# Transposed adjacency tile evacuated once from PSUM and split from SBUF, with the vector engine's per-step work reordered

A Trainium2 kernel in raw Bass, reviewed for correctness before it was run.

## The reference

~~~python
import numpy as np
import jax
import jax.numpy as jnp
def _softmax(x, axis=-1):
    return jax.nn.softmax(x, axis=axis)
def _gelu(x):
    return jax.nn.gelu(x, approximate=True)
def _silu(x):
    return jax.nn.silu(x)
def _sigmoid(x):
    return jax.nn.sigmoid(x)
def _layernorm(x, axis=-1, eps=1e-05):
    m = jnp.mean(x, axis=axis, keepdims=True)
    v = jnp.var(x, axis=axis, keepdims=True)
    return (x - m) / jnp.sqrt(v + eps)
def _scatter_add(tgt, idx, src, axis=0):
    return tgt.at[idx].add(src)
def _segment_sum(src, seg, n):
    return jax.ops.segment_sum(src, seg, n)
kernel_name = 'mk_adj_preln_d2_adj_r2_410171'
def setup_inputs(seed: int=0):
    np.random.seed(seed)
    _w = jnp.asarray
    def _rec_inputs():
        import jax
        import jax.numpy as jnp
        _gk = jax.random.key(seed)
        x = -0.0003929 + 0.9999 * jax.random.normal(jax.random.fold_in(_gk, 1), (8, 1024, 256), jnp.float32)
        _a = jax.random.bernoulli(jax.random.fold_in(_gk, 2), 0.00195312, (8, 1024, 1024))
        _a = jnp.logical_or(_a, jnp.swapaxes(_a, -1, -2))
        _a = jnp.logical_or(_a, jnp.eye(1024, dtype=bool))
        _af = _a.astype(jnp.float32)
        _af = _af * jax.random.uniform(jax.random.fold_in(_gk, 3), (8, 1024, 1024), jnp.float32, 0.05, 1)
        adj = _af
        return (x, adj)
    x, adj = _rec_inputs()
    def _L0_gnn_setup():
        import jax, jax.numpy as jnp
        import numpy as np
        B, N, C_IN, C_OUT = (8, 2048, 256, 256)
        key = jax.random.key(seed)
        k1, k2, k3, k4 = jax.random.split(key, 4)
        node_features = jax.random.normal(k1, (B, N, C_IN), dtype=jnp.float32)
        adj_matrix = jax.random.uniform(k2, (B, N, N), dtype=jnp.float32)
        W = jax.random.normal(k3, (C_IN, C_OUT), dtype=jnp.float32) / np.sqrt(C_IN)
        b = jax.random.normal(k4, (C_OUT,), dtype=jnp.float32) * 0.01
        return {'node_features': node_features, 'adj_matrix': adj_matrix, 'W': W, 'b': b}
    _L0_gnn_all = _L0_gnn_setup()
    _L0_gnn_in = {k: v for k, v in _L0_gnn_all.items() if k in ('W', 'b')}
    del _L0_gnn_all
    def _L1_gnn_setup():
        import jax, jax.numpy as jnp
        import numpy as np
        B, N, D = (8, 1024, 256)
        key = jax.random.key(seed)
        ks = jax.random.split(key, 8)
        scale = 0.5 / np.sqrt(D)
        x = jax.random.normal(ks[0], (B, N, D), dtype=jnp.float32)
        adj = jax.random.uniform(ks[1], (B, N, N), dtype=jnp.float32)
        Wq_w = jax.random.normal(ks[2], (D, D), dtype=jnp.float32) * scale
        Wk_w = jax.random.normal(ks[3], (D, D), dtype=jnp.float32) * scale
        Wv_w = jax.random.normal(ks[4], (D, D), dtype=jnp.float32) * scale
        Wq_b = jnp.zeros((D,), dtype=jnp.float32)
        Wk_b = jnp.zeros((D,), dtype=jnp.float32)
        Wv_b = jnp.zeros((D,), dtype=jnp.float32)
        return {'x': x, 'adj': adj, 'Wq_w': Wq_w, 'Wq_b': Wq_b, 'Wk_w': Wk_w, 'Wk_b': Wk_b, 'Wv_w': Wv_w, 'Wv_b': Wv_b}
    _L1_gnn_all = _L1_gnn_setup()
    _L1_gnn_in = {k: v for k, v in _L1_gnn_all.items() if k in ('Wq_w', 'Wq_b', 'Wk_w', 'Wk_b', 'Wv_w', 'Wv_b')}
    del _L1_gnn_all
    return {'x': x, 'adj': adj, 'L0_gnn_W': _L0_gnn_in['W'], 'L0_gnn_b': _L0_gnn_in['b'], 'L1_gnn_Wq_w': _L1_gnn_in['Wq_w'], 'L1_gnn_Wq_b': _L1_gnn_in['Wq_b'], 'L1_gnn_Wk_w': _L1_gnn_in['Wk_w'], 'L1_gnn_Wk_b': _L1_gnn_in['Wk_b'], 'L1_gnn_Wv_w': _L1_gnn_in['Wv_w'], 'L1_gnn_Wv_b': _L1_gnn_in['Wv_b']}
def reference(x, adj, L0_gnn_W, L0_gnn_b, L1_gnn_Wq_w, L1_gnn_Wq_b, L1_gnn_Wk_w, L1_gnn_Wk_b, L1_gnn_Wv_w, L1_gnn_Wv_b):
    import jax
    import jax.numpy as jnp
    def _L0_gnn_ref(node_features, adj_matrix, W, b):
        import jax, jax.numpy as jnp
        import numpy as np
        B, N, C_IN, C_OUT = (8, 2048, 256, 256)
        num_neighbours = adj_matrix.sum(axis=-1, keepdims=True)
        h = jnp.einsum('bni,io->bno', node_features, W) + b
        h = jnp.einsum('bnm,bmo->bno', adj_matrix, h)
        return h / num_neighbours
    def _L1_gnn_ref(x, adj, Wq_w, Wq_b, Wk_w, Wk_b, Wv_w, Wv_b):
        import jax, jax.numpy as jnp
        import numpy as np
        B, N, D = (8, 1024, 256)
        query = jnp.einsum('bnd,od->bno', x, Wq_w) + Wq_b
        keyt = jnp.einsum('bnd,od->bno', x, Wk_w) + Wk_b
        value = jnp.einsum('bnd,od->bno', x, Wv_w) + Wv_b
        weight = jnp.einsum('bqd,bkd->bqk', query, keyt)
        weight = adj * jnp.exp(weight)
        weight = weight / jnp.sum(weight, axis=2, keepdims=True)
        return jnp.einsum('bqk,bkd->bqd', weight, value)
    h = jnp.maximum(_layernorm(x, axis=-1), 0.0)
    x = x + _L0_gnn_ref(h, adj, L0_gnn_W, L0_gnn_b)
    h = jnp.maximum(_layernorm(x, axis=-1), 0.0)
    x = x + _L1_gnn_ref(h, adj, L1_gnn_Wq_w, L1_gnn_Wq_b, L1_gnn_Wk_w, L1_gnn_Wk_b, L1_gnn_Wv_w, L1_gnn_Wv_b)
    return x
_drawn_inputs = setup_inputs
def setup_inputs(seed=0):
    import zlib
    import numpy as np
    out = dict(_drawn_inputs(seed))
    spreads = {'L1_gnn_Wq_b': (0.0, 0.1), 'L1_gnn_Wk_b': (0.0, 0.8), 'L1_gnn_Wv_b': (0.0, 0.1)}
    factors = {'L0_gnn_b': 6.888}
    for name, (base, spread) in spreads.items():
        noise = np.random.default_rng([zlib.crc32(name.encode()), seed]).standard_normal(out[name].shape)
        drawn = base * np.exp(spread * noise) if base else spread * noise
        out[name] = jnp.asarray(drawn.astype(out[name].dtype))
    for name, factor in factors.items():
        out[name] = (out[name] * factor).astype(out[name].dtype)
    return out
~~~

## The kernel before

This version passed the check below.

~~~python
import concourse.bass as bass
from concourse import mybir
from contextlib import ExitStack
F32 = mybir.dt.float32
F32R = mybir.dt.float32r
ALU = mybir.AluOpType
ACT = mybir.ActivationFunctionType
AX = mybir.AxisListType
P = 128
EPS = 1e-5
def build(nc, x, adj, w0, b0, wq, bq, wk, bk, wv, bv, out):
    B, N, C = x.shape
    CH = C // P
    Q = 512
    NC = N // Q
    KT = N // P
    QT = Q // P
    TILES = NC * KT
    MH = N // Q
    VW = C + 2
    assert (CH, NC, KT, QT, TILES, MH) == (2, 2, 8, 4, 16, 2)
    LOOPS = B - 2
    adj_v = adj.rearrange("b (c r p) (h m) -> b c h p r m", c=NC, p=P, h=MH)
    x_v = x.rearrange("b (r p) d -> b p r d", p=P)
    out_v = out.rearrange("b (c r p) d -> b c p r d", c=NC, p=P)
    with ExitStack() as ctx:
        def sb(name, shape, dt=F32):
            return ctx.enter_context(nc.sbuf_tensor(name, shape, dt))
        def ps(name, shape):
            return ctx.enter_context(nc.psum_tensor(name, shape, F32))
        def sem(name):
            return ctx.enter_context(nc.semaphore(name))
        rows = sb("rows", [P, MH, QT, Q])
        a_t = sb("a_t", [P, NC, KT, Q])
        a_hi = sb("a_hi", [P, 2, Q], F32R)
        a_lo = sb("a_lo", [P, 2, Q], F32R)
        x_in = sb("x_in", [P, KT, C])
        xb = sb("xb", [P, KT, C])
        hf = sb("hf", [P, 2, C])
        h0_hi = sb("h0_hi", [P, KT, C], F32R)
        h0_lo = sb("h0_lo", [P, KT, C], F32R)
        g_hi = sb("g_hi", [P, CH, Q], F32R)
        g_lo = sb("g_lo", [P, CH, Q], F32R)
        scrap = sb("scrap", [P, Q])
        rsum = sb("rsum", [P, MH, QT])
        rsum2 = sb("rsum2", [P, QT])
        rinv0 = sb("rinv0", [P, QT])
        x1 = sb("x1", [P, KT, C])
        h1 = sb("h1", [P, QT, C])
        ht_hi = sb("ht_hi", [P, CH, N], F32R)
        ht_lo = sb("ht_lo", [P, CH, N], F32R)
        z_hi = sb("z_hi", [P, CH, N], F32R)
        z_lo = sb("z_lo", [P, CH, N], F32R)
        v_hi = sb("v_hi", [P, KT, VW], F32R)
        v_lo = sb("v_lo", [P, KT, C], F32R)
        gk = sb("gk", [P, KT])
        pf = sb("pf", [P, Q])
        p_hi = sb("p_hi", [P, 2, Q], F32R)
        p_lo = sb("p_lo", [P, 2, Q], F32R)
        rinv1 = sb("rinv1", [P, QT])
        o_sb = sb("o_sb", [P, QT, C])
        st0 = sb("st0", [P, QT, 6])
        mv0 = sb("mv0", [P, NC, QT, 2])
        ve0 = sb("ve0", [P, NC, QT])
        nm0 = sb("nm0", [P, NC, QT])
        rstd0 = sb("rstd0", [P, NC, QT])
        nmr0 = sb("nmr0", [P, NC, QT])
        st1 = sb("st1", [P, 2, 6])
        mv1 = sb("mv1", [P, 2, 2, 2])
        ve1 = sb("ve1", [P, 2, 2])
        nm1 = sb("nm1", [P, 2, 2])
        rstd1 = sb("rstd1", [P, 2, 2])
        nmr1 = sb("nmr1", [P, 2, 2])
        ident = sb("ident", [P, P])
        ones = sb("ones", [P, P])
        mhalf = sb("mhalf", [P, QT])
        w_hi = sb("w_hi", [P, CH, C], F32R)
        w_lo = sb("w_lo", [P, CH, C], F32R)
        m_hi = sb("m_hi", [P, CH, C], F32R)
        m_lo = sb("m_lo", [P, CH, C], F32R)
        wv_hi = sb("wv_hi", [P, CH, VW], F32R)
        wv_lo = sb("wv_lo", [P, CH, VW], F32R)
        b0_all = sb("b0_all", [P, C])
        bv_all = sb("bv_all", [P, C])
        bqk = sb("bqk", [P, 2, CH])
        bprod = sb("bprod", [P, CH])
        bz = sb("bz", [P, CH])
        s0 = sb("s0", [P, 1])
        w_f = x1[:, 0:CH, :]
        wq_f = x1[:, CH:2 * CH, :]
        wk_f = x1[:, 2 * CH:3 * CH, :]
        wv_f = x1[:, 3 * CH:4 * CH, :]
        bank_t = ps("bank_t", [P, Q])
        bank_s = ps("bank_s", [P, Q])
        agg = ps("agg", [P, CH, Q])
        att = ps("att", [P, QT, Q])
        rows_in = [sem(f"rows_in{h}") for h in range(MH)]
        x_got = sem("x_got")
        weights_in = sem("weights_in")
        biases_in = sem("biases_in")
        stored = sem("stored")
        ident_zero = sem("ident_zero")
        ident_ready = sem("ident_ready")
        bprod_ready = sem("bprod_ready")
        setup_pe = sem("setup_pe")
        setup_dve = sem("setup_dve")
        weights_ready = sem("weights_ready")
        tr_done = sem("tr_done")
        ah_done = sem("ah_done")
        y_done = sem("y_done")
        ht_done = sem("ht_done")
        z_done = sem("z_done")
        v_done = sem("v_done")
        s_done = sem("s_done")
        pv_done = sem("pv_done")
        a_hi_ready = sem("a_hi_ready")
        a_t_ready = sem("a_t_ready")
        rsum_ready = sem("rsum_ready")
        exp_ready = sem("exp_ready")
        g_hi_ready = sem("g_hi_ready")
        ht_hi_ready = sem("ht_hi_ready")
        z_hi_ready = sem("z_hi_ready")
        v_hi_ready = sem("v_hi_ready")
        hf_ready = sem("hf_ready")
        h1_ready = sem("h1_ready")
        a_lo_ready = sem("a_lo_ready")
        p_ready = sem("p_ready")
        p_hi_ready = sem("p_hi_ready")
        p_lo_ready = sem("p_lo_ready")
        g_lo_ready = sem("g_lo_ready")
        rsum2_ready = sem("rsum2_ready")
        rinv0_ready = sem("rinv0_ready")
        ht_lo_ready = sem("ht_lo_ready")
        z_lo_ready = sem("z_lo_ready")
        v_lo_ready = sem("v_lo_ready")
        gk_ready = sem("gk_ready")
        h0_hi_ready = sem("h0_hi_ready")
        h0_ready = sem("h0_ready")
        x1_ready = sem("x1_ready")
        x1_tile = sem("x1_tile")
        bn0 = sem("bn0")
        mv0_ready = sem("mv0_ready")
        st0_ready = sem("st0_ready")
        bn1 = sem("bn1")
        mv1_ready = sem("mv1_ready")
        st1_ready = sem("st1_ready")
        rinv1_ready = sem("rinv1_ready")
        out_ready = sem("out_ready")
        pow0 = sem("pow0")
        ln0_ready = sem("ln0_ready")
        pow1 = sem("pow1")
        ln1_ready = sem("ln1_ready")
        xb_ready = sem("xb_ready")
        x1b_ready = sem("x1b_ready")
        def nth(per, batch, n, by=1):
            value = (batch * per + (n + 1)) * by
            return max(value, 0) if isinstance(value, int) else value
        def turns(eng, step, setup):
            setup()
            for s in range(TILES):
                step(-1, s, False, True, True, False)
            step(0, 0, True, True, True, False)
            with eng.Fori(0, LOOPS) as i:
                for s in range(1, TILES):
                    step(i, s, True, True, True, True)
                step(i + 1, 0, True, True, True, True)
            for s in range(1, TILES):
                step(B - 2, s, True, True, False, True)
            step(B - 1, 0, True, False, False, True)
            for s in range(1, TILES):
                step(B - 1, s, True, False, False, True)
            step(B, 0, False, False, False, True)
        def norm_steps(i, s, layer1, layer0):
            if s in (1, 2) and layer1:
                return i, 1, s - 1
            if s in (9, 10) and layer0:
                return i + 1, 0, s - 9
            return None
        def relu_steps(i, s, layer1, layer0):
            return norm_steps(i, s - 1, layer1, layer0)
        def prep_steps(i, s, layer1, layer0):
            if s == 4 and layer1:
                return i, 1
            if s == 12 and layer0:
                return i + 1, 0
            return None
        def h0_steps(i, s, layer0, after):
            if 10 <= s and after:
                return i + 2, s - 10
            if s < 2 and layer0:
                return i + 1, 6 + s
            return None
        block = ctx.enter_context(nc.Block())
        @block.sync
        def _(sp):
            def load_rows(a, c, h):
                sp.dma_start(rows[:, h], adj_v[a, c, h]).then_inc(rows_in[h], 16)
            def load_x(a):
                sp.dma_start(x_in[:, :, :], x_v[a]).then_inc(x_got, 16)
            def setup():
                load_x(0)
                load_rows(0, 0, 0)
                load_rows(0, 0, 1)
            def step(i, s, layer1, layer0, after, before):
                b, a = i, i + 1
                c, t = s // KT, s % KT
                if s == 4 and after:
                    sp.wait_ge(xb_ready, nth(NC, a, 1))
                    sp.wait_ge(hf_ready, nth(KT, a, KT - 1))
                    load_x(a + 1)
                if t in (3, 7) and (layer0 if c == 0 else after):
                    sp.wait_ge(tr_done, nth(TILES, a, s))
                    sp.wait_ge(rsum_ready, nth(TILES, a, s))
                    load_rows(a + c, 1 - c, t // QT)
                if t == 0 and (before if c == 0 else layer1):
                    ob = b - 1 if c == 0 else b
                    sp.wait_ge(out_ready, nth(NC, ob, 1 - c))
                    sp.dma_start(out_v[ob, 1 - c], o_sb[:, :, :]).then_inc(stored, 16)
            turns(sp, step, setup)
            sp.wait_ge(stored, nth(NC, B - 1, NC - 1, 16))
        @block.gpsimd
        def _(pool):
            def add_b0(a, c):
                pool.wait_ge(x_got, nth(1, a, 0, 16))
                pool.wait_ge(x1_ready, nth(4, a - 1, 2 * c + 1))
                pool.tensor_tensor(xb[:, QT * c:QT * c + QT], x_in[:, QT * c:QT * c + QT],
                                   b0_all[:, None, :].to_broadcast([P, QT, C]),
                                   ALU.add).then_inc(xb_ready, 1)
            def rstd_x(a, c):
                pool.wait_ge(st0_ready, nth(NC, a, c))
                pool.wait_ge(hf_ready, nth(KT, a - 1, QT * c + QT - 1))
                pool.tensor_tensor(rstd0[:, c], ve0[:, c], mhalf[:, 0:QT], ALU.pow).then_inc(pow0, 1)
                pool.wait_ge(pow0, nth(NC, a, c))
                pool.tensor_tensor(nmr0[:, c], nm0[:, c], rstd0[:, c], ALU.mult).then_inc(ln0_ready, 1)
            def setup():
                pool.memset(ident[:, :], 0.0).then_inc(ident_zero, 1)
                pool.memset(mhalf[:, :], -0.5)
                pool.wait_ge(ident_zero, 1)
                pool.affine_select(out=ident[:, :], in_=ident[:, :], compare_op=ALU.not_equal,
                                   fill=1.0, base=0, pattern=[[-1, P]],
                                   channel_multiplier=1).then_inc(ident_ready, 1)
                pool.wait_ge(ident_ready, 1)
                rstd_x(0, 0)
                rstd_x(0, 1)
                pool.wait_ge(biases_in, 4 * 16)
                add_b0(0, 0)
            def step(i, s, layer1, layer0, after, before):
                a = i + 1
                ready = relu_steps(i, s - 1, layer1, layer0)
                if ready:
                    n, c, pair = ready
                    r = QT * c + 2 * pair
                    pool.wait_ge(h1_ready, nth(KT, n, r + 1))
                    pool.tensor_tensor(x1[:, r:r + 2], x1[:, r:r + 2],
                                       bv_all[:, None, :].to_broadcast([P, 2, C]),
                                       ALU.add).then_inc(x1b_ready, 1)
                if s == 3 and layer0:
                    add_b0(a, 1)
                if s == 11 and after:
                    add_b0(a + 1, 0)
                if s == 6 and after:
                    rstd_x(a + 1, 0)
                if s == 13 and after:
                    rstd_x(a + 1, 1)
                norm = norm_steps(i, s, layer1, layer0)
                if norm:
                    n, c, pair = norm
                    pool.wait_ge(st1_ready, nth(4, n, 2 * c + pair))
                    pool.tensor_tensor(rstd1[:, pair], ve1[:, pair], mhalf[:, 0:2],
                                       ALU.pow).then_inc(pow1, 1)
                    pool.wait_ge(pow1, nth(4, n, 2 * c + pair))
                    pool.tensor_tensor(nmr1[:, pair], nm1[:, pair], rstd1[:, pair],
                                       ALU.mult).then_inc(ln1_ready, 1)
            turns(pool, step, setup)
        @block.scalar
        def _(act):
            def h0_relu(a, r):
                act.wait_ge(ln0_ready, nth(NC, a, r // QT))
                act.wait_ge(h0_ready, nth(KT, a, r - 2))
                act.activation(hf[:, r % 2], x_in[:, r], ACT.Relu,
                               bias=nmr0[:, r // QT, r % QT:r % QT + 1],
                               scale=rstd0[:, r // QT, r % QT:r % QT + 1]).then_inc(hf_ready, 1)
            def setup():
                for dst, src in ((w_f, w0), (wq_f, wq), (wk_f, wk), (wv_f, wv)):
                    act.dma_start(dst, src.rearrange("(t p) d -> p t d", p=P)).then_inc(weights_in, 16)
                act.dma_start(b0_all[:, :], b0.rearrange("(a d) -> a d", a=1)
                              .to_broadcast([P, C])).then_inc(biases_in, 16)
                act.dma_start(bv_all[:, :], bv.rearrange("(a d) -> a d", a=1)
                              .to_broadcast([P, C])).then_inc(biases_in, 16)
                with nc.allow_non_contiguous_dma(reason="two vectors of 256 down the partitions"):
                    act.dma_start(bqk[:, 0], bq.rearrange("(t p) -> p t", p=P)).then_inc(biases_in, 16)
                    act.dma_start(bqk[:, 1], bk.rearrange("(t p) -> p t", p=P)).then_inc(biases_in, 16)
                for r in range(6):
                    h0_relu(0, r)
            def step(i, s, layer1, layer0, after, before):
                b, a = i, i + 1
                c, t = s // KT, s % KT
                prep = prep_steps(i, s, layer1, layer0)
                if prep:
                    n, half = prep
                    cols = slice(Q * half, Q * half + Q)
                    for k, bank in enumerate((bank_t, bank_s)):
                        act.wait_ge(ht_done, nth(4, n, 2 * half + k))
                        act.activation(ht_hi[:, k, cols], bank[:, :], ACT.Copy).then_inc(ht_hi_ready, 1)
                    for k, bank in enumerate((bank_s, bank_t)):
                        act.wait_ge(z_done, nth(4, n, 2 * half + k))
                        act.activation(z_hi[:, k, cols], bank[:, :], ACT.Identity,
                                       bias=bz[:, k:k + 1]).then_inc(z_hi_ready, 1)
                    for k, bank in enumerate((bank_s, bank_t) * 2):
                        act.wait_ge(v_done, nth(KT, n, QT * half + k))
                        act.activation(v_hi[:, QT * half + k, 0:C], bank[:, 0:C],
                                       ACT.Copy).then_inc(v_hi_ready, 1)
                if layer1:
                    act.wait_ge(s_done, nth(TILES, b, s))
                    if t in (0, 4) and c == 0:
                        act.wait_ge(gk_ready, nth(KT, b, t + QT - 1))
                    act.activation(bank_s[:, :], bank_s[:, :], ACT.Exp,
                                   bias=gk[:, t:t + 1]).then_inc(exp_ready, 1)
                if t == 0 and (layer0 if c else layer1):
                    n = a if c else b
                    for k in range(CH):
                        if k == 0:
                            act.wait_ge(ah_done, nth(TILES, n, (s - 1) % TILES))
                        act.activation(g_hi[:, k], agg[:, k], ACT.Copy).then_inc(g_hi_ready, 1)
                if layer0:
                    act.wait_ge(tr_done, nth(TILES, a, s))
                    act.activation(a_hi[:, s % 2], bank_t[:, :], ACT.Copy).then_inc(a_hi_ready, 1)
                    if t % QT == 0:
                        act.wait_ge(rows_in[t // QT], nth(NC, a, c, 16))
                    act.wait_ge(rsum2_ready, nth(NC, a, c - 2 if t else c - 1))
                    act.activation(scrap[:, :], rows[:, t // QT, t % QT], ACT.Copy,
                                   accum_out=rsum[:, t // QT, t % QT:t % QT + 1]).then_inc(rsum_ready, 1)
                relu = relu_steps(i, s, layer1, layer0)
                if relu:
                    n, cc, pair = relu
                    act.wait_ge(ln1_ready, nth(4, n, 2 * cc + pair))
                    if pair == 0:
                        act.wait_ge(ht_done, nth(4, n, 2 * cc - 1))
                    for k in range(2):
                        r = 2 * pair + k
                        act.activation(h1[:, r], x1[:, QT * cc + r], ACT.Relu,
                                       bias=nmr1[:, pair, k:k + 1],
                                       scale=rstd1[:, pair, k:k + 1]).then_inc(h1_ready, 1)
                if layer0:
                    act.wait_ge(a_lo_ready, nth(TILES, a, s))
                    act.wait_ge(p_ready, nth(TILES, a - 1, s))
                    act.activation(a_t[:, c, t], bank_t[:, :], ACT.Copy).then_inc(a_t_ready, 1)
                h0 = h0_steps(i, s, layer0, after)
                if h0:
                    h0_relu(*h0)
            turns(act, step, setup)
        @block.vector
        def _(dve):
            def h0_split(a, r):
                dve.wait_ge(hf_ready, nth(KT, a, r))
                dve.wait_ge(ah_done, nth(TILES, a - 1, KT + r))
                dve.tensor_copy(h0_hi[:, r], hf[:, r % 2]).then_inc(h0_hi_ready, 1)
                dve.wait_ge(h0_hi_ready, nth(KT, a, r))
                dve.tensor_tensor(h0_lo[:, r], hf[:, r % 2], h0_hi[:, r],
                                  ALU.subtract).then_inc(h0_ready, 1)
            def stats_x(a, c):
                dve.wait_ge(x_got, nth(1, a, 0, 16))
                for r in range(QT):
                    dve.bn_stats(st0[:, r], x_in[:, QT * c + r]).then_inc(bn0, 1)
                dve.wait_ge(bn0, nth(KT, a, QT * c + QT - 1))
            def moments_x(a, c):
                for r in range(QT):
                    dve.bn_aggr(mv0[:, c, r], st0[:, r]).then_inc(mv0_ready, 1)
                dve.wait_ge(ln0_ready, nth(NC, a - 1, c))
                dve.wait_ge(mv0_ready, nth(KT, a, QT * c + QT - 1))
                dve.tensor_scalar(ve0[:, c], mv0[:, c, :, 1], EPS, None, ALU.add)
                dve.tensor_scalar(nm0[:, c], mv0[:, c, :, 0], -1.0, None, ALU.mult).then_inc(st0_ready, 1)
            links = [0]
            def link(ins):
                links[0] += 1
                ins.then_inc(setup_dve, 1)
                dve.wait_ge(setup_dve, links[0])
            def setup():
                for c in range(NC):
                    stats_x(0, c)
                    moments_x(0, c)
                for r in range(6):
                    h0_split(0, r)
                dve.memset(ones[:, :], 1.0)
                dve.memset(v_hi[:, :, C:VW].bitcast(F32), 1.0)
                dve.memset(wv_hi[:, :, C + 1:VW].bitcast(F32), 0.0)
                dve.memset(wv_lo[:, :, C + 1:VW].bitcast(F32), 0.0)
                dve.wait_ge(biases_in, 4 * 16)
                dve.wait_ge(weights_in, 4 * 16)
                dve.tensor_tensor(bprod[:, :], bqk[:, 0], bqk[:, 1], ALU.mult).then_inc(bprod_ready, 1)
                link(dve.tensor_copy(w_hi[:, :, :], w_f))
                dve.tensor_tensor(w_lo[:, :, :], w_f, w_hi[:, :, :], ALU.subtract)
                dve.wait_ge(setup_pe, 1)
                for k in range(CH):
                    link(dve.tensor_copy(m_hi[:, k], att[:, k, 0:C]))
                    dve.tensor_tensor(m_lo[:, k], att[:, k, 0:C], m_hi[:, k], ALU.subtract)
                    link(dve.tensor_copy(wv_hi[:, k, 0:C + 1], att[:, CH + k, 0:C + 1]))
                    dve.tensor_tensor(wv_lo[:, k, 0:C + 1], att[:, CH + k, 0:C + 1],
                                      wv_hi[:, k, 0:C + 1], ALU.subtract)
                link(dve.tensor_copy(bz[:, :], att[:, 0, C:C + CH]))
                dve.tensor_copy(s0[:, :], att[:, 0, C + CH:C + CH + 1]).then_inc(weights_ready, 1)
                dve.wait_ge(weights_ready, 1)
            def step(i, s, layer1, layer0, after, before):
                b, a = i, i + 1
                c, t = s // KT, s % KT
                prep = prep_steps(i, s, layer1, layer0)
                if prep:
                    n, half = prep
                    cols = slice(Q * half, Q * half + Q)
                    for k, bank in enumerate((bank_t, bank_s)):
                        dve.wait_ge(ht_hi_ready, nth(4, n, 2 * half + k))
                        dve.tensor_tensor(ht_lo[:, k, cols], bank[:, :], ht_hi[:, k, cols],
                                          ALU.subtract).then_inc(ht_lo_ready, 1)
                    for k, bank in enumerate((bank_s, bank_t)):
                        dve.wait_ge(z_hi_ready, nth(4, n, 2 * half + k))
                        dve.scalar_tensor_tensor(z_lo[:, k, cols], bank[:, :], bz[:, k:k + 1],
                                                 z_hi[:, k, cols], ALU.add,
                                                 ALU.subtract).then_inc(z_lo_ready, 1)
                    for k, bank in enumerate((bank_s, bank_t) * 2):
                        kt = QT * half + k
                        dve.wait_ge(v_hi_ready, nth(KT, n, kt))
                        dve.tensor_tensor(v_lo[:, kt], bank[:, 0:C], v_hi[:, kt, 0:C],
                                          ALU.subtract).then_inc(v_lo_ready, 1)
                        dve.tensor_scalar(gk[:, kt:kt + 1], bank[:, C:C + 1], s0[:, 0:1], None,
                                          ALU.add).then_inc(gk_ready, 1)
                if layer1:
                    dve.wait_ge(exp_ready, nth(TILES, b, s))
                    dve.wait_ge(a_t_ready, nth(TILES, b, s))
                    dve.wait_ge(p_lo_ready, nth(TILES, b, s - 1))
                    dve.tensor_tensor(pf[:, :], bank_s[:, :], a_t[:, c, t], ALU.mult).then_inc(p_ready, 1)
                    dve.wait_ge(p_ready, nth(TILES, b, s))
                    dve.tensor_copy(p_hi[:, s % 2], pf[:, :]).then_inc(p_hi_ready, 1)
                norm = norm_steps(i, s, layer1, layer0)
                if norm:
                    n, cc, pair = norm
                    dve.wait_ge(y_done, nth(4, n, 2 * cc + pair))
                    dve.wait_ge(rinv0_ready, nth(NC, n, cc))
                    dve.wait_ge(xb_ready, nth(NC, n, cc))
                    for k in range(2):
                        r = 2 * pair + k
                        ins = dve.scalar_tensor_tensor(x1[:, QT * cc + r], bank_t[:, C * k:C * k + C],
                                                       rinv0[:, r:r + 1], xb[:, QT * cc + r],
                                                       ALU.mult, ALU.add)
                    ins.then_inc(x1_ready, 1)
                    dve.wait_ge(x1_ready, nth(4, n, 2 * cc + pair))
                    for k in range(2):
                        dve.bn_stats(st1[:, k], x1[:, QT * cc + 2 * pair + k]).then_inc(bn1, 1)
                    dve.wait_ge(bn1, nth(KT, n, QT * cc + 2 * pair + 1))
                if s in (6, 13) and after:
                    stats_x(a + 1, s // KT)
                if layer1:
                    dve.wait_ge(p_hi_ready, nth(TILES, b, s))
                    dve.tensor_tensor(p_lo[:, s % 2], pf[:, :], p_hi[:, s % 2],
                                      ALU.subtract).then_inc(p_lo_ready, 1)
                if t == 0 and (layer0 if c else layer1):
                    n = a if c else b
                    for k in range(CH):
                        dve.wait_ge(g_hi_ready, nth(4, n, 2 * (1 - c) + k))
                        dve.tensor_tensor(g_lo[:, k], agg[:, k], g_hi[:, k],
                                          ALU.subtract).then_inc(g_lo_ready, 1)
                    dve.wait_ge(rsum_ready, nth(TILES, n, (s - 1) % TILES))
                    dve.tensor_tensor(rsum2[:, :], rsum[:, 0], rsum[:, 1], ALU.add).then_inc(rsum2_ready, 1)
                    dve.wait_ge(rsum2_ready, nth(NC, n, 1 - c))
                    dve.reciprocal(rinv0[:, :], rsum2[:, :]).then_inc(rinv0_ready, 1)
                if layer0:
                    dve.wait_ge(a_hi_ready, nth(TILES, a, s))
                    dve.tensor_tensor(a_lo[:, s % 2], bank_t[:, :], a_hi[:, s % 2],
                                      ALU.subtract).then_inc(a_lo_ready, 1)
                if norm:
                    n, cc, pair = norm
                    for k in range(2):
                        dve.bn_aggr(mv1[:, pair, k], st1[:, k]).then_inc(mv1_ready, 1)
                    dve.wait_ge(mv1_ready, nth(KT, n, QT * cc + 2 * pair + 1))
                    dve.tensor_scalar(ve1[:, pair], mv1[:, pair, :, 1], EPS, None, ALU.add)
                    dve.tensor_scalar(nm1[:, pair], mv1[:, pair, :, 0], -1.0, None,
                                      ALU.mult).then_inc(st1_ready, 1)
                if s in (6, 13) and after:
                    moments_x(a + 1, s // KT)
                h0 = h0_steps(i, s, layer0, after)
                if h0:
                    h0_split(*h0)
                if t == 0 and (before if c == 0 else layer1):
                    ob = b - 1 if c == 0 else b
                    oc = 1 - c
                    dve.wait_ge(pv_done, nth(TILES, ob, (s - 1) % TILES))
                    dve.reciprocal(rinv1[:, :], att[:, :, C]).then_inc(rinv1_ready, 1)
                    dve.wait_ge(rinv1_ready, nth(NC, ob, oc))
                    dve.wait_ge(x1b_ready, nth(4, ob, 2 * oc + 1))
                    dve.wait_ge(stored, nth(NC, ob, oc - 1, 16))
                    for r in range(QT):
                        ins = dve.scalar_tensor_tensor(o_sb[:, r], att[:, r, 0:C], rinv1[:, r:r + 1],
                                                       x1[:, QT * oc + r], ALU.mult, ALU.add)
                    ins.then_inc(out_ready, 1)
            turns(dve, step, setup)
        @block.tensor
        def _(pe):
            def three(dst, l_hi, l_lo, r_hi, r_lo, start, stop):
                n = r_lo.shape[-1]
                pe.matmul(dst, l_hi, r_hi, start=start, stop=False)
                pe.matmul(dst[:, 0:n], l_hi, r_lo, start=False, stop=False)
                return pe.matmul(dst, l_lo, r_hi, start=False, stop=stop)
            def setup():
                pe.wait_ge(ident_ready, 1)
                pe.wait_ge(bprod_ready, 1)
                pe.wait_ge(biases_in, 4 * 16)
                pe.wait_ge(weights_in, 4 * 16)
                for k in range(CH):
                    ch = slice(P * k, P * k + P)
                    for o in range(CH):
                        pe.matmul(att[:, k, 0:C], wk_f[:, o, ch], wq_f[:, o, :],
                                  start=(o == 0), stop=(o == CH - 1))
                    for o in range(CH):
                        pe.transpose(att[:, CH + k, P * o:P * o + P], wv_f[:, o, ch], ident[:, :])
                    for o in range(CH):
                        pe.matmul(att[:, CH + k, C:C + 1], wk_f[:, o, ch], bqk[:, 0, o:o + 1],
                                  start=(o == 0), stop=(o == CH - 1))
                for k in range(CH):
                    for o in range(CH):
                        pe.matmul(att[:, 0, C + k:C + k + 1], wq_f[:, o, P * k:P * k + P],
                                  bqk[:, 1, o:o + 1], start=(o == 0), stop=(o == CH - 1))
                for o in range(CH):
                    mm = pe.matmul(att[:, 0, C + CH:C + CH + 1], ones[:, :], bprod[:, o:o + 1],
                                   start=(o == 0), stop=(o == CH - 1))
                mm.then_inc(setup_pe, 1)
                pe.wait_ge(weights_ready, 1)
            def step(i, s, layer1, layer0, after, before):
                b, a = i, i + 1
                c, t = s // KT, s % KT
                def free_t_of_transposes(n, tile):
                    pe.wait_ge(a_t_ready, nth(TILES, n, tile))
                def scores():
                    if prep:
                        pe.wait_ge(gk_ready, nth(KT, prep[0], QT * prep[1] + 2))
                    elif s == 0:
                        pe.wait_ge(p_ready, nth(TILES, b - 1, TILES - 1))
                    else:
                        pe.wait_ge(p_ready, nth(TILES, b, s - 1))
                    for k in range(CH):
                        mm = three(bank_s[:, :], z_hi[:, k, P * t:P * t + P], z_lo[:, k, P * t:P * t + P],
                                   ht_hi[:, k, Q * c:Q * c + Q], ht_lo[:, k, Q * c:Q * c + Q],
                                   k == 0, k == CH - 1)
                    mm.then_inc(s_done, 1)
                def aggregate(n, tile):
                    m = tile % KT
                    if m == 0:
                        pe.wait_ge(g_lo_ready, nth(4, n, 4 * (tile // KT) // 2 - 1))
                    if tile < KT:
                        pe.wait_ge(h0_ready, nth(KT, n, m))
                    pe.wait_ge(a_lo_ready, nth(TILES, n, tile))
                    for k in range(CH):
                        ch = slice(P * k, P * k + P)
                        mm = three(agg[:, k], h0_hi[:, m, ch], h0_lo[:, m, ch],
                                   a_hi[:, tile % 2], a_lo[:, tile % 2], m == 0, m == KT - 1)
                    mm.then_inc(ah_done, 1)
                def transposes():
                    if t % QT == 0:
                        pe.wait_ge(rows_in[t // QT], nth(NC, a, c, 16))
                    if norm:
                        pe.wait_ge(x1_ready, nth(4, norm[0], 2 * norm[1] + norm[2]))
                    elif prep:
                        pe.wait_ge(gk_ready, nth(KT, prep[0], QT * prep[1] + 3))
                    else:
                        free_t_of_transposes(a, s - 1)
                    h, m = t // QT, t % QT
                    for r in range(QT):
                        mm = pe.transpose(bank_t[:, P * r:P * r + P], rows[:, h, r, P * m:P * m + P],
                                          ident[:, :])
                    mm.then_inc(tr_done, 1)
                def values(n, tile):
                    kt = tile % KT
                    if kt == 0:
                        pe.wait_ge(out_ready, nth(NC, n, tile // KT - 1))
                    pe.wait_ge(p_lo_ready, nth(TILES, n, tile))
                    for r in range(QT):
                        q = slice(P * r, P * r + P)
                        mm = three(att[:, r, 0:VW], p_hi[:, tile % 2, q], p_lo[:, tile % 2, q],
                                   v_hi[:, kt], v_lo[:, kt], kt == 0, kt == KT - 1)
                    mm.then_inc(pv_done, 1)
                def y_pair(n, cc, pair):
                    pe.wait_ge(g_lo_ready, nth(4, n, 2 * cc + 1))
                    if layer0:
                        free_t_of_transposes(a, s - 1)
                    elif pair:
                        pe.wait_ge(x1_ready, nth(4, n, 2 * cc))
                    else:
                        free_t_of_transposes(n, TILES - 1)
                    for r in range(2):
                        q = slice(P * (2 * pair + r), P * (2 * pair + r) + P)
                        for k in range(CH):
                            mm = three(bank_t[:, C * r:C * r + C], g_hi[:, k, q], g_lo[:, k, q],
                                       w_hi[:, k], w_lo[:, k], k == 0, k == CH - 1)
                    mm.then_inc(y_done, 1)
                def prep_transposes(n, half):
                    pe.wait_ge(h1_ready, nth(KT, n, QT * half + QT - 1))
                    if layer0:
                        free_t_of_transposes(a, s - 1)
                    for k, bank in enumerate((bank_t, bank_s)):
                        if k and layer1:
                            pe.wait_ge(p_ready, nth(TILES, b, s - 1))
                        for r in range(QT):
                            mm = pe.transpose(bank[:, P * r:P * r + P], h1[:, r, P * k:P * k + P],
                                              ident[:, :])
                        mm.then_inc(ht_done, 1)
                def prep_z_and_v(n, half):
                    cols = slice(Q * half, Q * half + Q)
                    pe.wait_ge(ht_lo_ready, nth(4, n, 2 * half + 1))
                    for d, bank in enumerate((bank_s, bank_t)):
                        for k in range(CH):
                            dd = slice(P * d, P * d + P)
                            mm = three(bank[:, :], m_hi[:, k, dd], m_lo[:, k, dd],
                                       ht_hi[:, k, cols], ht_lo[:, k, cols], k == 0, k == CH - 1)
                        mm.then_inc(z_done, 1)
                    for r, bank in enumerate((bank_s, bank_t) * 2):
                        if r < 2:
                            pe.wait_ge(z_lo_ready, nth(4, n, 2 * half + r))
                        else:
                            pe.wait_ge(gk_ready, nth(KT, n, QT * half + r - 2))
                        kt = QT * half + r
                        for k in range(CH):
                            mm = three(bank[:, 0:VW], ht_hi[:, k, P * kt:P * kt + P],
                                       ht_lo[:, k, P * kt:P * kt + P], wv_hi[:, k], wv_lo[:, k],
                                       k == 0, k == CH - 1)
                        mm.then_inc(v_done, 1)
                norm = norm_steps(i, s, layer1, layer0)
                prep = prep_steps(i, s, layer1, layer0)
                late = (b - 1, TILES - 1) if s == 0 else (b, s - 1)
                has_late = before if s == 0 else layer1
                agg_of = (b, TILES - 1) if s == 0 else (a, s - 1)
                has_agg = layer1 if s == 0 else layer0
                if prep:
                    prep_transposes(*prep)
                    if has_late:
                        values(*late)
                    prep_z_and_v(*prep)
                if layer1:
                    scores()
                if norm:
                    y_pair(*norm)
                if has_agg:
                    aggregate(*agg_of)
                if layer0:
                    transposes()
                if has_late and not prep:
                    values(*late)
            turns(pe, step, setup)
_INS = ["x", "adj", "L0_gnn_W", "L0_gnn_b", "L1_gnn_Wq_w", "L1_gnn_Wq_b", "L1_gnn_Wk_w",
        "L1_gnn_Wk_b", "L1_gnn_Wv_w", "L1_gnn_Wv_b"]
def kernel(**inputs):
    import numpy as _np
    import concourse.bacc as _bacc
    from concourse.bass_utils import run_bass_kernel_spmd as _run
    nc = _bacc.Bacc("TRN2", target_bir_lowering=False, num_devices=1)
    arrays, args = {}, []
    for name in _INS:
        a = _np.ascontiguousarray(inputs[name])
        arrays[f"in_{name}_dram"] = a
        args.append(nc.dram_tensor(f"in_{name}_dram", a.shape, mybir.dt.from_np(a.dtype),
                                   kind="ExternalInput").ap())
    out = nc.dram_tensor("out_dram", inputs["x"].shape, F32, kind="ExternalOutput").ap()
    build(nc, *args, out)
    r = _run(nc, [arrays], core_ids=[0])
    return r.results[0]["out_dram"]
~~~

## The change

The scalar engine now copies each transposed adjacency tile out of `bank_t` into `a_t` at once and forms `a_hi` from that SBUF copy, and the vector engine takes `a_lo` from `a_t` as well. This frees `bank_t` after one read, so the tensor engine can start its next transposes, projections or preparation earlier. On the vector engine, the `p_hi` rounding moves behind the residual update `x1`, and the row-sum total with its reciprocal moves to the end of the step. The aim is to put the work that the tensor engine waits for first.

~~~diff
--- before.py
+++ after.py
@@ -322,10 +322,13 @@
                         if k == 0:
                             act.wait_ge(ah_done, nth(TILES, n, (s - 1) % TILES))
                         act.activation(g_hi[:, k], agg[:, k], ACT.Copy).then_inc(g_hi_ready, 1)
                 if layer0:
+                    act.wait_ge(p_ready, nth(TILES, a - 1, s))
                     act.wait_ge(tr_done, nth(TILES, a, s))
-                    act.activation(a_hi[:, s % 2], bank_t[:, :], ACT.Copy).then_inc(a_hi_ready, 1)
+                    act.activation(a_t[:, c, t], bank_t[:, :], ACT.Copy).then_inc(a_t_ready, 1)
+                    act.wait_ge(a_t_ready, nth(TILES, a, s))
+                    act.activation(a_hi[:, s % 2], a_t[:, c, t], ACT.Copy).then_inc(a_hi_ready, 1)
                     if t % QT == 0:
                         act.wait_ge(rows_in[t // QT], nth(NC, a, c, 16))
                     act.wait_ge(rsum2_ready, nth(NC, a, c - 2 if t else c - 1))
                     act.activation(scrap[:, :], rows[:, t // QT, t % QT], ACT.Copy,
@@ -340,12 +343,8 @@
                         r = 2 * pair + k
                         act.activation(h1[:, r], x1[:, QT * cc + r], ACT.Relu,
                                        bias=nmr1[:, pair, k:k + 1],
                                        scale=rstd1[:, pair, k:k + 1]).then_inc(h1_ready, 1)
-                if layer0:
-                    act.wait_ge(a_lo_ready, nth(TILES, a, s))
-                    act.wait_ge(p_ready, nth(TILES, a - 1, s))
-                    act.activation(a_t[:, c, t], bank_t[:, :], ACT.Copy).then_inc(a_t_ready, 1)
                 h0 = h0_steps(i, s, layer0, after)
                 if h0:
                     h0_relu(*h0)
             turns(act, step, setup)
@@ -427,10 +426,8 @@
                     dve.wait_ge(exp_ready, nth(TILES, b, s))
                     dve.wait_ge(a_t_ready, nth(TILES, b, s))
                     dve.wait_ge(p_lo_ready, nth(TILES, b, s - 1))
                     dve.tensor_tensor(pf[:, :], bank_s[:, :], a_t[:, c, t], ALU.mult).then_inc(p_ready, 1)
-                    dve.wait_ge(p_ready, nth(TILES, b, s))
-                    dve.tensor_copy(p_hi[:, s % 2], pf[:, :]).then_inc(p_hi_ready, 1)
                 norm = norm_steps(i, s, layer1, layer0)
                 if norm:
                     n, cc, pair = norm
                     dve.wait_ge(y_done, nth(4, n, 2 * cc + pair))
@@ -441,8 +438,12 @@
                         ins = dve.scalar_tensor_tensor(x1[:, QT * cc + r], bank_t[:, C * k:C * k + C],
                                                        rinv0[:, r:r + 1], xb[:, QT * cc + r],
                                                        ALU.mult, ALU.add)
                     ins.then_inc(x1_ready, 1)
+                if layer1:
+                    dve.wait_ge(p_ready, nth(TILES, b, s))
+                    dve.tensor_copy(p_hi[:, s % 2], pf[:, :]).then_inc(p_hi_ready, 1)
+                if norm:
                     dve.wait_ge(x1_ready, nth(4, n, 2 * cc + pair))
                     for k in range(2):
                         dve.bn_stats(st1[:, k], x1[:, QT * cc + 2 * pair + k]).then_inc(bn1, 1)
                     dve.wait_ge(bn1, nth(KT, n, QT * cc + 2 * pair + 1))
@@ -457,15 +458,11 @@
                     for k in range(CH):
                         dve.wait_ge(g_hi_ready, nth(4, n, 2 * (1 - c) + k))
                         dve.tensor_tensor(g_lo[:, k], agg[:, k], g_hi[:, k],
                                           ALU.subtract).then_inc(g_lo_ready, 1)
-                    dve.wait_ge(rsum_ready, nth(TILES, n, (s - 1) % TILES))
-                    dve.tensor_tensor(rsum2[:, :], rsum[:, 0], rsum[:, 1], ALU.add).then_inc(rsum2_ready, 1)
-                    dve.wait_ge(rsum2_ready, nth(NC, n, 1 - c))
-                    dve.reciprocal(rinv0[:, :], rsum2[:, :]).then_inc(rinv0_ready, 1)
                 if layer0:
                     dve.wait_ge(a_hi_ready, nth(TILES, a, s))
-                    dve.tensor_tensor(a_lo[:, s % 2], bank_t[:, :], a_hi[:, s % 2],
+                    dve.tensor_tensor(a_lo[:, s % 2], a_t[:, c, t], a_hi[:, s % 2],
                                       ALU.subtract).then_inc(a_lo_ready, 1)
                 if norm:
                     n, cc, pair = norm
                     for k in range(2):
@@ -490,8 +487,14 @@
                     for r in range(QT):
                         ins = dve.scalar_tensor_tensor(o_sb[:, r], att[:, r, 0:C], rinv1[:, r:r + 1],
                                                        x1[:, QT * oc + r], ALU.mult, ALU.add)
                     ins.then_inc(out_ready, 1)
+                if t == 0 and (layer0 if c else layer1):
+                    n = a if c else b
+                    dve.wait_ge(rsum_ready, nth(TILES, n, (s - 1) % TILES))
+                    dve.tensor_tensor(rsum2[:, :], rsum[:, 0], rsum[:, 1], ALU.add).then_inc(rsum2_ready, 1)
+                    dve.wait_ge(rsum2_ready, nth(NC, n, 1 - c))
+                    dve.reciprocal(rinv0[:, :], rsum2[:, :]).then_inc(rinv0_ready, 1)
             turns(dve, step, setup)
         @block.tensor
         def _(pe):
             def three(dst, l_hi, l_lo, r_hi, r_lo, start, stop):
~~~

## The check

The check is the build for the chip, then a run in the instruction-level simulator with its race detector on. The run must end, and the outputs must be finite and agree with the reference within bounds. The ways it can end:

A. it passes
B. a data race: two accesses to the same memory (SBUF, PSUM or DRAM) that nothing orders, a PSUM bank conflict among them
C. a semaphore race: a wait that different increments can meet, or an increment or clear that is not ordered with a wait and can change what the wait sees
D. deadlock or hang: instructions wait on each other for ever, whether the build finds the cycle, the simulator stops, or the run times out
E. NaN or inf turns up in an output or on the way
F. wrong values: finite, but they differ from the reference by more than the check allows
G. a read of memory that was never written or still holds another tile's data, or an access out of bounds
H. the build refuses the kernel: no space, an operand or instruction that the hardware rules do not allow, or a check of the builder such as low-precision accumulation
I. the chip stops the program with an error

## The review, before the run

**`bank_t`.** PE writes it and ACT reads it after `act.wait_ge(tr_done, nth(TILES, a, s))`. PE reuses it after `a_t_ready` through `free_t_of_transposes`. Previously `a_t_ready` also covered the DVE read for `a_lo`. That read now comes from `a_t`, so the single ACT read is enough. Safe.

**`a_t`.** The old batch's reader is the `pf` multiply of the same step, and `act.wait_ge(p_ready, nth(TILES, a - 1, s))` precedes the overwrite. ACT issues its `Exp` earlier in the step and DVE multiplies before it needs anything new, so this wait forms no cycle. ACT waits on `a_t_ready` before it reads `a_t` for `a_hi`. DVE's `a_lo` waits on `a_hi_ready`, which follows. Safe.

**`a_hi` and `a_lo`, two slots.** Tile s overwrites tile s-2. `tr_done(s)` follows `aggregate(s-1)` and `aggregate(s-2)` in PE order, and the latter waited on `a_lo_ready(s-2)`. Both the PE reads and the DVE read of the old `a_hi` are therefore finished. Safe.

**`p_hi` after `x1`.** `x1` needs `y_done`. `y_pair` needs `g_lo_ready` and `bank_t`, not `p_hi`. `values(s)` runs in PE step s+1. Safe.

**Numerics and dtypes.** `a_t` is an fp32 copy of the same values, and the hi/lo split is unchanged.

**`rsum2` and `rinv0`, the place that deserves the least trust.** The block now stands last in DVE's step, behind `h0_split(*h0)` and the output block. ACT waits for it in the middle of the same step: `act.wait_ge(rsum2_ready, nth(NC, a, c - 2 if t else c - 1))`. After that wait ACT still has `h0_relu(*h0)` to run.

- Step 8 (c=1, t=0): `h0_steps` returns None, so DVE waits for no later ACT work on that path. In the first turn ACT needs 1, and DVE supplies it at the end of step (-1, 8). This is fine.
- Step (-1, 0): ACT waits for `nth(2, 0, -1)` = 0. This passes.
- Step (0, 0), the call `step(0, 0, True, True, True, False)`: a=1, c=0, t=0. ACT waits for `nth(2, 1, -1)` = 2. The only increment so far came from step (-1, 8), so the value is 1. The second increment is DVE's block in this same step (n=b=0).

DVE must first pass `h0_split`. `h0_steps(0, 0, True, True)` takes `if s < 2 and layer0: return i + 1, 6 + s`, giving (1, 6). `dve.wait_ge(hf_ready, nth(KT, a, r))` then needs 8 + 7 = 15.

`hf_ready` counts:
- setup: 6;
- steps (-1, 0) and (-1, 1): 2, making 8;
- steps (-1, 10) to (-1, 15): 6, making 14.

The fifteenth is `h0_relu(1, 6)`, the last thing ACT does in step (0, 0), after its `rsum2_ready` wait.

So ACT waits for `rsum2_ready` 2, which DVE gives only after `hf_ready` 15, which ACT gives only after that wait. Both engines issue in program order, so neither can step past. Before the change, the total stood ahead of `a_lo` and `h0_split`, which broke the cycle.

The other engines cannot help. Only DVE increments `rsum2_ready` and only ACT increments `hf_ready`. PE can reach step (0, 1), where `transposes` waits for an `x1_ready` that DVE never gives. SP and Pool then stall too.

**Anything earlier.** Setup and the first turn have `layer1` False. Their `a_t`, `a_hi`, `a_lo`, `bank_t` and `rsum` orders were closed above. The `rows` loads in the steps still wait on `tr_done` and `rsum_ready`. No race, bad operand or unwritten read appears before step (0, 0).

Chances: A 2%, B 2%, C 1%, D 93%, E 0.5%, F 0.5%, G 0.5%, H 0.5%, I 0%.

Forecast: D.

## The result

The version deadlocked.

~~~text
DeadlockException: Deadlock detected!
simulate(): machine quiescent with 17 timeline(s) still parked — deadlock:
  core 0 I-1445: parked on SemWait { wait: SyncWait { sync_type: semaphore, id: 128, ant_name: Some("hf_ready"), wait_mode: sem_ge_imm, wait_value: Some(15), wait_reg: None }, receive_overhead_ns: 11 }
  core 0 I-230: parked on SemWait { wait: SyncWait { sync_type: semaphore, id: 150, ant_name: Some("st1_ready"), wait_mode: sem_ge_reg, wait_value: None, wait_reg: Some("Pool_tmp_227") }, receive_overhead_ns: 35 }
  core 0 I-232: parked on DeviceAcquire { device: Engine { engine: Pool, component: WAIT_STAGE }, role: OTHER, parts: DeviceParts { mask: 65535, mode: 0 } }
  core 0 I-234: parked on DeviceAcquire { device: Engine { engine: Pool, component: WAIT_STAGE }, role: OTHER, parts: DeviceParts { mask: 65535, mode: 0 } }
  core 0 I-2832: parked on DeviceAcquire { device: Engine { engine: PE, component: WAIT_STAGE }, role: OTHER, parts: DeviceParts { mask: 65535, mode: 0 } }
  core 0 I-2832: parked on SemWait { wait: SyncWait { sync_type: semaphore, id: 143, ant_name: Some("x1_ready"), wait_mode: sem_ge_reg, wait_value: None, wait_reg: Some("PE_tmp_2829") }, receive_overhead_ns: 29 }
  core 0 I-2833: parked on DeviceAcquire { device: Engine { engine: PE, component: WAIT_STAGE }, role: OTHER, parts: DeviceParts { mask: 65535, mode: 0 } }
  core 0 I-2834: parked on DeviceAcquire { device: Engine { engine: PE, component: WAIT_STAGE }, role: OTHER, parts: DeviceParts { mask: 65535, mode: 0 } }
  core 0 I-2835: parked on DeviceAcquire { device: Engine { engine: PE, component: WAIT_STAGE }, role: OTHER, parts: DeviceParts { mask: 65535, mode: 0 } }
  core 0 I-2837: parked on DeviceAcquire { device: Engine { engine: PE, component: WAIT_STAGE }, role: OTHER, parts: DeviceParts { mask: 65535, mode: 0 } }
  core 0 I-555: parked on DeviceAcquire { device: Engine { engine: Activation, component: WAIT_STAGE }, role: OTHER, parts: DeviceParts { mask: 65535, mode: 0 } }
  core 0 I-555: parked on SemWait { wait: SyncWait { sync_type: semaphore, id: 135, ant_name: Some("rsum2_ready"), wait_mode: sem_ge_imm, wait_value: Some(2), wait_reg: None }, receive_overhead_ns: 8 }
  core 0 I-557: parked on DeviceAcquire { device: Engine { engine: Activation, component: WAIT_STAGE }, role: OTHER, parts: DeviceParts { mask: 65535, mode: 0 } }
  core 0 I-82: parked on SemWait { wait: SyncWait { sync_type: semaphore, id: 112, ant_name: Some("tr_done"), wait_mode: sem_ge_reg, wait_value: None, wait_reg: Some("SP_tmp_79") }, receive_overhead_ns: 0 }
[cut]
~~~

## The repair

A later version passed the same check. Against the failing version:

~~~diff
--- before.py
+++ after.py
@@ -42,7 +42,7 @@
         g_hi = sb("g_hi", [P, CH, Q], F32R)
         g_lo = sb("g_lo", [P, CH, Q], F32R)
         scrap = sb("scrap", [P, Q])
-        rsum = sb("rsum", [P, MH, QT])
+        rsum = sb("rsum", [P, NC, MH, QT])
         rsum2 = sb("rsum2", [P, QT])
         rinv0 = sb("rinv0", [P, QT])
         x1 = sb("x1", [P, KT, C])
@@ -330,9 +330,10 @@
                     act.activation(a_hi[:, s % 2], a_t[:, c, t], ACT.Copy).then_inc(a_hi_ready, 1)
                     if t % QT == 0:
                         act.wait_ge(rows_in[t // QT], nth(NC, a, c, 16))
-                    act.wait_ge(rsum2_ready, nth(NC, a, c - 2 if t else c - 1))
+                    if t == 0:
+                        act.wait_ge(rsum2_ready, nth(NC, a - 1, c))
                     act.activation(scrap[:, :], rows[:, t // QT, t % QT], ACT.Copy,
-                                   accum_out=rsum[:, t // QT, t % QT:t % QT + 1]).then_inc(rsum_ready, 1)
+                                   accum_out=rsum[:, c, t // QT, t % QT:t % QT + 1]).then_inc(rsum_ready, 1)
                 relu = relu_steps(i, s, layer1, layer0)
                 if relu:
                     n, cc, pair = relu
@@ -491,7 +492,7 @@
                 if t == 0 and (layer0 if c else layer1):
                     n = a if c else b
                     dve.wait_ge(rsum_ready, nth(TILES, n, (s - 1) % TILES))
-                    dve.tensor_tensor(rsum2[:, :], rsum[:, 0], rsum[:, 1], ALU.add).then_inc(rsum2_ready, 1)
+                    dve.tensor_tensor(rsum2[:, :], rsum[:, 1 - c, 0], rsum[:, 1 - c, 1], ALU.add).then_inc(rsum2_ready, 1)
                     dve.wait_ge(rsum2_ready, nth(NC, n, 1 - c))
                     dve.reciprocal(rinv0[:, :], rsum2[:, :]).then_inc(rinv0_ready, 1)
             turns(dve, step, setup)
~~~

## Which parts matter

Each of these was run through the same check:

- only the part of the repair at lines 45 to 45 (from `rsum = sb("rsum", [P, MH, QT])`) of the failing version: was refused by the build ("AssertionError: activation accum_out must be a scalar (free_size=1), got 4 /   line 275, in build: @block.scalar /   line 350, in _: turns(act, step, setup)")
- only the part of the repair at lines 333 to 335 (from `act.wait_ge(rsum2_ready, nth(NC, a, c - 2 if t else c - 1))`) of the failing version: was refused by the build ("IndexError: too many indices for AP: access pattern is 3-dimensional, but 4 were indexed /   line 275, in build: @block.scalar /   line 351, in _: turns(act, step, setup)")
- only the part of the repair at lines 494 to 494 (from `dve.tensor_tensor(rsum2[:, :], rsum[:, 0], rsum[:, 1], ALU.add).then_i`) of the failing version: was refused by the build ("AssertionError: tensor_tensor free size mismatch: AP[0] has 4 elements per partition, AP[1] has 1 elements per partition /   line 351, in build: @block.vector /   line 497, in _: turns(dve, step, setup)")
- the repair without its part at lines 45 to 45 (from `rsum = sb("rsum", [P, MH, QT])`) of the failing version: was refused by the build ("IndexError: too many indices for AP: access pattern is 3-dimensional, but 4 were indexed /   line 275, in build: @block.scalar /   line 351, in _: turns(act, step, setup)")
- the repair without its part at lines 333 to 335 (from `act.wait_ge(rsum2_ready, nth(NC, a, c - 2 if t else c - 1))`) of the failing version: was refused by the build ("AssertionError: activation accum_out must be a scalar (free_size=1), got 4 /   line 275, in build: @block.scalar /   line 350, in _: turns(act, step, setup)")
- the repair without its part at lines 494 to 494 (from `dve.tensor_tensor(rsum2[:, :], rsum[:, 0], rsum[:, 1], ALU.add).then_i`) of the failing version: was refused by the build ("AssertionError: tensor_tensor free size mismatch: AP[0] has 4 elements per partition, AP[1] has 8 elements per partition /   line 352, in build: @block.vector /   line 498, in _: turns(dve, step, setup)")

## Why

**The fault.** The change moved the block ending in `dve.reciprocal(rinv0[:, :], rsum2[:, :])` to the end of the DVE step, behind `h0_split(*h0)`. ACT's wait on its result kept its place and value: `act.wait_ge(rsum2_ready, nth(NC, a, c - 2 if t else c - 1))`. That wait stands ahead of ACT's own `h0_relu(*h0)` in the same step.

**Code order in `step(0, 0, True, True, True, False)`.** Here a = 1, c = 0, t = 0.
- ACT: `Exp`, `g_hi`, `a_t`, `a_hi`, the `rsum2_ready` wait, the `scrap` activation, then `h0_relu(1, 6)`.
- DVE: `pf`, `p_hi`, `p_lo`, `g_lo`, `a_lo`, `h0_split(1, 6)`, then the `rsum2` block. The output block is skipped because `before` is False.

**The counts.**
- ACT waits for nth(2, 1, -1) = 2. Step (-1, 0) has `layer1` False, so DVE adds nothing there. Step (-1, 8) gives 1. The second increment is the block at the end of DVE's step (0, 0).
- `h0_split(1, 6)` waits for hf_ready nth(8, 1, 6) = 15. Setup gives 6, steps (-1, 0) and (-1, 1) give 2, and steps (-1, 10) to (-1, 15) give 6, which makes 14. The fifteenth is the `h0_relu(1, 6)` that ACT has not reached.

ACT therefore waits for an increment that stands after DVE's wait, and DVE waits for one that stands after ACT's wait. The message shows both with these values: `hf_ready` with `wait_value: Some(15)` and `rsum2_ready` with `wait_value: Some(2)`, each in immediate form, as fits a step outside the loop.

**The other semaphore waits shown follow.** PE goes on to step (0, 1), where `transposes` needs x1_ready nth(4, 0, 2) = 3. Only steps (-1, 9) and (-1, 10) have given one each. Pool's `st1_ready` also comes from DVE. SP's `tr_done` comes from the parked PE.

**Why the old version ran.** The block stood before `a_lo` and `h0_split`. Its addition waited for `rsum_ready` of the previous step, so ACT's wait could be met before DVE needed the new `hf`.

**The repair.** It leaves the block at the end of the step and relaxes the wait. ACT now waits only at t = 0, for `nth(NC, a - 1, c)`, which is 2a + c - 1 instead of 2a + c. At step (0, 0) that is 1, already given in step (-1, 8). ACT then reaches `h0_relu(1, 6)`, and DVE passes.

The lower value is sound only because `rsum` gains an `NC` axis. ACT writes half c while the total reads half `1 - c`. The reader that must be finished is then the total of the same half one batch earlier, and 2a + c - 1 counts exactly that one. Dropping the wait for t > 0 loses nothing, since the old value there was also 2a + c - 1. This is a cure and not a silenced check.

**What the runs of parts settle.** All six were refused by the build over the rank or size of `rsum`. They show that the three edits depend on each other in shape, and say nothing about the deadlock. By the arithmetic, the wait line breaks the cycle, and the axis, with ACT's write at `c` and the total's read at `1 - c`, makes it safe. The lower wait on the old single `rsum` would leave ACT's write unordered with the total's read (not run). Putting the block back ahead of `h0_split` should also break the cycle (not run).

The early `a_t` copy, the `a_hi` and `a_lo` reads from `a_t` and the later `p_hi` all stay in the version that passed, and none of them is a wait or an increment of the cycle.

## On a chip

It would hang on a chip too: the two waits are in the program itself, and ACT and DVE each take their instructions in order. The Trainium skill's "Debugging Trainium Hangs" lists an unsatisfiable set of semaphore waits first among the kernel-level causes; no chip run is shown.

## The review in hindsight

The review was right, both in the letter and in the place. The deciding step was to treat the moved `rsum2` block as a producer and ask what now stands before it on DVE and after its waiter on ACT. It did so at the one kind of step where both fall together, with t = 0, an `h0` row due and both layers on.

It did not stop at step 8, where `h0_steps` returns None and the order holds. It went on to step (0, 0) and counted `rsum2_ready` 1 against 2 and `hf_ready` 14 against 15. The values waited for, 2 and 15, are those in the tool's message. It also foresaw PE stopping in `transposes` on `x1_ready`; the message shows PE parked on that semaphore. No real flaw stands out.

## What to carry to other kernels

When a block that increments a semaphore is moved later in an engine's step, list every wait it now stands behind. For each, check whether the increment comes from an engine that is itself waiting, earlier in its own order, for the moved block, directly or through other engines. Count this at every kind of step, above all the first in which both conditional parts are active, since one kind may be safe and another not. If a writer's wait for a free buffer must be relaxed because the reader now runs late, give the buffer another slot, index the write and the read by it, and recompute which earlier reader the wait has to cover.
